# A change to a kernel

A Trainium2 kernel in Tile for eight cores. Each change is traced through the code before it is run; then its result is given, and at the end why.

## The kernel

This version passes the check below.

~~~python
from concourse import mybir
from concourse import bass
from concourse.replica_groups import get_dma_mask_from_physical
from concourse.libnrt import PhysicalAddress
from concourse.replica_groups import logical_to_physical_core_id
BF = mybir.dt.bfloat16
F32 = mybir.dt.float32
U32 = mybir.dt.uint32
AF = mybir.ActivationFunctionType
ALU = mybir.AluOpType
AX = mybir.AxisListType
ET = mybir.EngineType
N_ARMS = 128
def input_shard_spec():
    eight = ("core_a", "core_b", "hbm")
    return {"x": (eight, None, None), "cond_128": (eight, None)}
def kernel(tc, ins, outs):
    nc = tc.nc
    out = outs[0]
    x_in = ins["x"]
    W_in = ins["L0_ffn_W_base"]
    ps_space = bass.MemoryType.PSUM
    with (
        tc.tile_pool(name="sb", bufs=1) as sb,
        tc.tile_pool(name="tp", bufs=1, space=ps_space) as ps_tp,
        tc.tile_pool(name="xt", bufs=2, space=ps_space) as ps_xt,
        tc.tile_pool(name="sm", bufs=2, space=ps_space) as ps_sm,
        tc.tile_pool(name="op", bufs=3, space=ps_space) as ps_op,
    ):
        def T_(shape, dt, name):
            return sb.tile(shape, dt, name=name, tag=name)
        pieces = [(t, 256 * q, 256) for t, q in ((0, 0), (0, 1), (1, 0), (1, 1), (0, 2), (1, 2), (0, 3), (1, 3))]
        NP = len(pieces)
        mine = [T_([128, w], BF, f"mine{j}") for j, (_, _, w) in enumerate(pieces)]
        recv = [T_([128, 7, w], BF, f"recv{j}") for j, (_, _, w) in enumerate(pieces)]
        embT = T_([128, 4], BF, "embT")
        W0 = T_([128, 128], BF, "W0")
        W1 = T_([128, 128], BF, "W1")
        W2 = T_([128, 8], BF, "W2")
        rows = T_([128, 264], BF, "rows")
        wt = T_([128, 4, 64], BF, "wt")
        bk2 = T_([8, 2, 64], BF, "bk2")
        xs = T_([128, 2, 1024], BF, "xs")
        Gn = T_([128, 1024], BF, "Gn")
        Bn = T_([128, 8, 2, 64], BF, "Bn")
        Bl = T_([128, 8, 8, 8], BF, "Bl")
        wd = T_([128, 2, 1024], BF, "wd")
        WT0 = T_([128, 8, 256], BF, "WT0")
        wq = T_([96, 1024], BF, "wq")
        wmine = [T_([128, 256], BF, f"wmine{h}") for h in range(3)]
        every = [T_([128, 8, 256], BF, f"every{h}") for h in range(3)]
        ident = T_([128, 128], BF, "ident")
        ones = T_([128, 128], BF, "ones")
        iota8 = T_([128, 8], U32, "iota8")
        hs = T_([128, 2, 2, 64], BF, "hs")
        BD = T_([128, 2, 128], BF, "BD")
        Db = T_([128, 2, 128], BF, "Db")
        Bt = T_([128, 1024], BF, "Bt")
        xv = x_in[:, :, :].rearrange("(t b) i d -> (b i) t d", t=2)
        def dch(ap2d):
            return ap2d.rearrange("p (c m) -> p c m", c=8)
        with nc.allow_non_contiguous_dma(reason="small transposed loads"):
            nc.gpsimd.dma_start(out=embT[:], in_=ins["cond_128"][:, :].rearrange("b e -> e b"))
        with tc.collective(replica_groups=[list(range(8))], shared_outs=[r[:] for r in recv] + [e[:] for e in every], sems=NP + 4) as cc:
            with tc.manual_schedule(engines={ET.PE, ET.DVE, ET.Activation, ET.SP, ET.Pool}):
                nc.scalar.preload_act_table(AF.Gelu)
                nc.vector.memset(ident[:], 1.0)
                nc.vector.memset(ones[:], 1.0)
                nc.vector.memset(rows[:], 0.0)
                with nc.allow_non_contiguous_dma(reason="small transposed loads"):
                    pid = nc.scalar.partition_id()
                    wdv = W_in[0:256, :].rearrange("(u p) d -> p u d", u=2)
                    nc.sync.dma_start(out=W0[:], in_=ins["L0_cond_W0"][:, :])
                    nc.sync.dma_start(out=rows[0:1, 0:128], in_=ins["L0_cond_b0"][:].rearrange("(o k) -> o k", o=1))
                    nc.sync.dma_start(out=W1[:], in_=ins["L0_cond_W1"][:, :])
                    nc.sync.dma_start(out=W2[:], in_=ins["L0_cond_W2"][:, :])
                    nc.sync.dma_start(out=wt[:], in_=ins["L0_cond_weight"][:, :, :, :].rearrange("(t k) o i u -> (k o) t (i u)", t=4))
                    nc.sync.dma_start(out=xs[:, 0, :], in_=xv[:, 0])
                    nc.sync.dma_start(out=wd[:, :, 0:512], in_=wdv[:, :, 0:512])
                    nc.sync.dma_start(out=Gn[8:72, :], in_=ins["L0_ffn_A"][:, :, :].rearrange("e r d -> (e r) d"))
                    for h in range(3):
                        nc.scalar.dma_start(out=wq[32 * h:32 * h + 32, :], in_=W_in[256 * h + 256:256 * h + 512, :].rearrange("(r j) d -> r j d", r=8)[bass.ds(pid, 1)].rearrange("r j d -> (r j) d"))
                    nc.sync.dma_start(out=wd[:, :, 512:1024], in_=wdv[:, :, 512:1024])
                    nc.sync.dma_start(out=Bl[:].rearrange("p e l r -> p e (l r)"), in_=ins["L0_ffn_B"][:, :, :].rearrange("e (p l) r -> p e (l r)", l=8))
                    nc.sync.dma_start(out=xs[:, 1, :], in_=xv[:, 1])
                    nc.gpsimd.dma_start(out=rows[0:1, 128:256], in_=ins["L0_cond_b1"][:].rearrange("(o k) -> o k", o=1))
                    nc.gpsimd.dma_start(out=rows[0:1, 256:264], in_=ins["L0_cond_b2"][:].rearrange("(o k) -> o k", o=1))
                    nc.gpsimd.affine_select(out=ident[:], in_=ident[:], compare_op=ALU.is_equal, fill=0.0, base=0, pattern=[[-1, 128]], channel_multiplier=1)
                    nc.gpsimd.dma_start(out=Gn[0:8, :], in_=ins["L0_ffn_gate_W"][:, :])
                    nc.gpsimd.dma_start(out=bk2[:], in_=ins["L0_cond_bias_k"][:, :].unsqueeze(1).to_broadcast([8, 2, 64]))
                nc.gpsimd.iota(iota8[:], pattern=[[1, 8]], base=0, channel_multiplier=0, allow_small_or_imprecise_dtypes=True)
                nc.gpsimd.memset(BD[:], 0.0)
                def warm_up(k, n=1, m=128):
                    warm = ps_op.tile([128, 512], F32, name="warm", tag="op")
                    for _ in range(k):
                        nc.tensor.matmul(warm[:, 0:m * n].rearrange("p (a b) -> p a b", a=n), ones[:], ones[:, 0:m].unsqueeze(1).to_broadcast([128, n, m]), start=True, stop=True)
                dv, ac = nc.vector.tensor_copy, nc.scalar.copy
                h1 = T_([128, 4], BF, "h1")
                h2 = T_([128, 4], BF, "h2")
                warm_up(15)
                p1 = ps_sm.tile([128, 4], F32, name="p1", tag="sm")
                nc.tensor.matmul(p1[:], W0[:], embT[:], start=True, stop=False)
                nc.tensor.matmul(p1[:], rows[:, 0:128], ones[:, 0:4], start=False, stop=True)
                warm_up(5)
                nc.scalar.activation(h1[:], p1[:], AF.Gelu)
                p2 = ps_sm.tile([128, 4], F32, name="p2", tag="sm")
                nc.tensor.matmul(p2[:], W1[:], h1[:], start=True, stop=False)
                nc.tensor.matmul(p2[:], rows[:, 128:256], ones[:, 0:4], start=False, stop=True)
                warm_up(4)
                nc.scalar.activation(h2[:], p2[:], AF.Gelu)
                nc.scalar.preload_act_table(AF.Exp)
                lp = ps_sm.tile([128, 2, 8], F32, name="lp", tag="sm")
                for b in range(2):
                    for t in range(2):
                        nc.tensor.matmul(lp[64 * b:64 * b + 64, t, :], h2[:, 2 * t + b:2 * t + b + 1].to_broadcast([128, 64]), W2[:], start=(t == 0), stop=False)
                    nc.tensor.matmul(lp[64 * b:64 * b + 64], ones[:, 0:64], rows[:, 256:264].unsqueeze(1).to_broadcast([128, 2, 8]), start=False, stop=True)
                wkb = T_([128, 64, 8], BF, "wkb")
                bkT = T_([128, 8], F32, "bkT")
                wkp = ps_xt.tile([128, 4, 128], BF, name="wkp", tag="xp")
                wt2 = T_([128, 4, 2, 64], BF, "wt2")
                nc.vector.tensor_copy(wt2[:], wt[:].unsqueeze(2).to_broadcast([128, 4, 2, 64]))
                warm_up(4)
                for t in range(4):
                    nc.tensor.transpose(wkp[:, t, :], wt2[:, t].rearrange("p u i -> p (u i)"), ident[:])
                warm_up(4)
                mn = T_([128, 2], F32, "mn")
                ex = T_([128, 2, 8], BF, "ex")
                zs = T_([128, 2], F32, "zs")
                rz = T_([128, 2], F32, "rz")
                rzh = T_([128, 2], F32, "rzh")
                nc.vector.tensor_reduce(mn[:], lp[:], AX.X, ALU.max, negate=True)
                for t in range(2):
                    nc.scalar.activation(ex[:, t, :], lp[:, t, :], AF.Exp, bias=mn[:, t:t + 1], accum_out=zs[:, t:t + 1])
                dv(wkb[:].rearrange("p o (t k) -> p t k o", t=4), wkp[:].rearrange("p t (k o) -> p t k o", k=2))
                prod = T_([128, 2, 64, 8], BF, "prod")
                ag = T_([128, 2], F32, "ag")
                agj = T_([128, 2, 8], F32, "agj")
                def conv_mul(eng, t):
                    eng.tensor_tensor(prod[:, t], wkb[:], ex[:, t, :].unsqueeze(1).to_broadcast([128, 64, 8]), ALU.mult)
                def conv_sum(eng, t, fill=()):
                    p = prod[:, t]
                    for f in fill[0:1]:
                        f()
                    eng.tensor_tensor(p[:, :, 0:4], p[:, :, 0:4], p[:, :, 4:8], ALU.add)
                    for f in fill[1:2]:
                        f()
                    eng.tensor_tensor(p[:, :, 0:2], p[:, :, 0:2], p[:, :, 2:4], ALU.add)
                    for f in fill[2:3]:
                        f()
                    for b in range(2):
                        sl = slice(64 * b, 64 * b + 64)
                        eng.tensor_tensor(BD[sl, t, sl], p[sl, :, 0], p[sl, :, 1], ALU.add)
                def conv_ag(t):
                    nc.vector.scalar_tensor_tensor(agj[:, t, :], bkT[:], 1.0, ex[:, t, :], ALU.mult, ALU.mult, accum_out=ag[:, t:t + 1])
                def conv_db(t):
                    nc.vector.tensor_scalar(Db[:, t, :], ident[:], ag[:, t:t + 1], None, ALU.mult)
                GT = T_([128, 8, 72], BF, "GT")
                xT = T_([128, 2, 8, 128], BF, "xT")
                hsT = T_([128, 2, 128], BF, "hsT")
                ops = {}
                def conv_bias(t):
                    xps = []
                    for g in range(2):
                        xp = ps_xt.tile([128, 4, 128], F32, name="xp", tag="xp")
                        nc.tensor.matmul(xp[:], ones[:], Db[:, t, :].unsqueeze(1).to_broadcast([128, 4, 128]), start=True, stop=False)
                        xps.append(xp)
                    return xps
                def conv(t, xps, copies):
                    for g in range(2):
                        for c in range(4):
                            nc.tensor.matmul(xps[g][:, c, :], dch(xs[:, t])[:, 4 * g + c], BD[:, t, :], start=False, stop=(c == 3))
                        copies[g](xT[:, t, 4 * g:4 * g + 4, :], xps[g][:])
                def gate_mm(t):
                    lg = ps_sm.tile([128, 72], F32, name="lg", tag="sm")
                    for c in range(8):
                        nc.tensor.matmul(lg[:], xT[:, t, c, :], GT[:, c, :], start=(c == 0), stop=(c == 7))
                    return lg
                def gate(t, lg):
                    m8 = T_([128, 8], F32, f"m8{t}")
                    ix = T_([128, 8], U32, f"ix{t}")
                    nb = T_([128, 1], F32, f"nb{t}")
                    tg = T_([128, 8], F32, f"tg{t}")
                    eq = T_([128, 2, 8], F32, f"eq{t}")
                    wd = T_([128, 2, 8], F32, f"wd{t}")
                    nc.vector.max(m8[:], lg[:, 0:8])
                    nc.vector.tensor_scalar(nb[:], m8[:, 0:1], m8[:, 1:2], rzh[:, t:t + 1], ALU.add, ALU.mult)
                    nc.vector.max_index(ix[:], m8[:], lg[:, 0:8])
                    nc.scalar.activation(tg[:], lg[:, 0:8], AF.Tanh, bias=nb[:], scale=rz[:, t:t + 1])
                    nc.vector.tensor_tensor(eq[:], iota8[:].unsqueeze(1).to_broadcast([128, 2, 8]), ix[:, 0:2].unsqueeze(2).to_broadcast([128, 2, 8]), ALU.is_equal)
                    nc.vector.scalar_tensor_tensor(wd[:], tg[:].unsqueeze(1).to_broadcast([128, 2, 8]), 1.0, eq[:], ALU.add, ALU.mult)
                    nc.vector.tensor_tensor(
                        hs[:, t].rearrange("p j (e r) -> p j e r", e=8),
                        lg[:, 8:72].rearrange("p (e r) -> p e r", e=8).unsqueeze(1).to_broadcast([128, 2, 8, 8]),
                        wd[:].unsqueeze(3).to_broadcast([128, 2, 8, 8]),
                        ALU.mult,
                    )
                def gate_T(t):
                    hp = ps_sm.tile([128, 128], BF, name="hp", tag="sm")
                    nc.tensor.transpose(hp[:], hs[:, t].rearrange("p j f -> p (j f)"), ident[:])
                    dv(hsT[:, t, :], hp[:])
                def w_rhs(q, c):
                    return WT0[:, c, :] if q == 0 else every[q - 1][:, :, 32 * c:32 * c + 32]
                def main(j):
                    t, c0, w = pieces[j]
                    op = ps_op.tile([128, 256], F32, name="op", tag="op")
                    ops[j] = op
                    for c in range(8):
                        nc.tensor.matmul(op[:], xT[:, t, c, :], w_rhs(c0 // 256, c), start=(c == 0), stop=False)
                def finish(j):
                    t, c0, w = pieces[j]
                    nc.tensor.matmul(ops[j][:], hsT[:, t, :], Bt[:, c0:c0 + w], start=False, stop=True)
                    nc.vector.scalar_tensor_tensor(mine[j][:], ops[j][:], rz[:, t:t + 1], xs[:, t, c0:c0 + w], ALU.mult, ALU.add)
                def wd_T(g, pool, tag):
                    wp = pool.tile([128, 4, 2, 128], BF, name="wp", tag=tag)
                    for c in range(4):
                        for u in range(2):
                            nc.tensor.transpose(wp[:, c, u, :], wd[:, u, 512 * g + 128 * c:512 * g + 128 * c + 128], ident[:])
                    return wp
                def wd_out(eng, g, wp):
                    eng(WT0[:, 4 * g:4 * g + 4, :].rearrange("p c (u o) -> p c u o", u=2), wp[:])
                def send_w(h):
                    dv(wmine[h][:].rearrange("p (c j) -> p c j", c=8), wqp[:, :, 32 * h:32 * h + 32])
                    return cast_w(h)
                def cast_w(h):
                    winc = cc.remote_dma_broadcast_einops(every[h][:], wmine[h][:], remote_sem=cc.sems[NP + h], repeat="R p f -> S p R f")
                    cc.wait_inc(cc.sems[NP + h], winc, acquire=[every[h][:]])
                wp0 = wd_T(0, ps_tp, "tp")
                wd_out(ac, 0, wp0)
                bkp = ps_sm.tile([128, 8], F32, name="bkp", tag="sm")
                nc.tensor.matmul(bkp[:], bk2[:].rearrange("k u o -> k (u o)"), ident[0:8, 0:8], start=True, stop=True)
                gp = ps_sm.tile([128, 8, 72], BF, name="gp", tag="sm")
                for c in range(8):
                    nc.tensor.transpose(gp[:, c, :], dch(Gn[0:72, :])[:, c], ident[0:72, 0:72])
                conv_mul(nc.gpsimd, 1)
                conv_sum(nc.gpsimd, 1)
                conv_mul(nc.vector, 0)
                conv_sum(nc.vector, 0, [lambda: dv(bkT[:], bkp[:]), lambda: conv_ag(0), lambda: conv_db(0)])
                xp0 = conv_bias(0)
                dv(GT[:], gp[:])
                conv(0, xp0, [ac, dv])
                wqp = ps_op.tile([128, 8, 96], BF, name="wqp", tag="op")
                for c in range(8):
                    nc.tensor.transpose(wqp[:, c, :], wq[:, 128 * c:128 * c + 128], ident[0:96, 0:96])
                send_w(0)
                wp1 = wd_T(1, ps_op, "op")
                wd_out(ac, 1, wp1)
                nc.vector.reciprocal(rz[:], zs[:])
                nc.vector.tensor_scalar(rzh[:], rz[:], -0.5, None, ALU.mult)
                lg0 = gate_mm(0)
                send_w(1)
                for u in range(2):
                    dv(Bn[:, :, u].rearrange("p l (e r) -> p l e r", e=8), Bl[:].rearrange("p e l r -> p l e r"))
                gate(0, lg0)
                bp = ps_tp.tile([128, 8, 128], BF, name="bp", tag="tp")
                for l in range(8):
                    nc.tensor.transpose(bp[:, l, :], Bn[:, l].rearrange("p u f -> p (u f)"), ident[:])
                ac(Bt[:].rearrange("p (o l) -> p l o", l=8), bp[:])
                main(0)
                gate_T(0)
                finish(0)
                dv(wmine[2][:].rearrange("p (c j) -> p c j", c=8), wqp[:, :, 64:96])
                conv_ag(1)
                conv_db(1)
                xp1 = conv_bias(1)
                conv(1, xp1, [ac, ac])
                main(1)
                finish(1)
                lg1 = gate_mm(1)
                gate(1, lg1)
                main(2)
                gate_T(1)
                finish(2)
                main(3)
                finish(3)
            ov = out[:, :, :].flatten().rearrange("(r t p c) -> r t p c", r=8, t=2, p=128)
            def sends(arm, js, last=False):
                rank = arm.logical % 8
                base = arm.logical - rank
                if rank:
                    dst = PhysicalAddress.from_phys(logical_to_physical_core_id(base, arm.node_id_4), node_id=arm.node_id_4)
                    mask = get_dma_mask_from_physical(arm.pa.phys, dst.phys)
                    for j in js:
                        cc.remote_dma(recv[j][:, rank - 1, :], mine[j][:], remote_sem=cc.sems[j], local_sem=cc.sems[NP + 3], pid=dst.pnc, routing_id=dst.rid, dma_engine_mask=mask)
                    if last:
                        cc.wait_inc(cc.sems[NP + 3], NP * mask.bit_count(), acquire_for_writing=[m[:] for m in mine], block_collective=True)
                    return
                for j in js:
                    t, c0, w = pieces[j]
                    nc.gpsimd.dma_start(out=ov[0, t, :, c0:c0 + w], in_=mine[j][:])
                if last:
                    inc = 0
                    for r in range(1, 8):
                        src = logical_to_physical_core_id(base + r, arm.node_id_4)
                        inc += get_dma_mask_from_physical(src, arm.pa.phys).bit_count()
                    cc.wait_entry_barrier(synchronizes=[r[:] for r in recv])
                    for j, (t, c0, w) in enumerate(pieces):
                        cc.wait_inc(cc.sems[j], inc, acquire=[recv[j][:]])
                        nc.sync.dma_start(out=ov[1:8, t, :, c0:c0 + w].rearrange("r p c -> p r c"), in_=recv[j][:])
            for arm in tc.SwitchCoreId([ET.Pool], n=N_ARMS):
                sends(arm, (0, 1))
            with tc.manual_schedule(engines={ET.PE, ET.DVE, ET.Activation, ET.SP, ET.Pool}):
                cast_w(2)
                for j in range(4, 8):
                    main(j)
                    finish(j)
            for arm in tc.SwitchCoreId([ET.Pool, ET.SP], n=N_ARMS):
                sends(arm, range(2, 8), last=True)
~~~

## The check

Each version is built for the chip and then run in the instruction-level simulator with its race detector on. The run must end, and the outputs must be finite and agree with the reference within bounds. A version can fail by a data race, a semaphore race, a deadlock, NaN or inf, wrong values, a read of memory that it has not written, or a refusal by the build. The simulator fills memory that was never written with NaN and refuses most reads of bytes that still belong to an earlier tile. Tile gives a tile its slot at its first write; tiles of one tag take their slots in the order in which the code first writes them, while other ready work may be reordered; a deadlock over slots is found when the kernel is built.

## Change 1, to the kernel above

~~~diff
--- before.py
+++ after.py
@@ -37,12 +37,13 @@
         W0 = T_([128, 128], BF, "W0")
         W1 = T_([128, 128], BF, "W1")
         W2 = T_([128, 8], BF, "W2")
-        rows = T_([128, 264], BF, "rows")
+        rows = T_([128, 8], BF, "rows")
         wt = T_([128, 4, 64], BF, "wt")
-        bk2 = T_([8, 2, 64], BF, "bk2")
+        bkc = T_([128, 4], BF, "bkc")
+        b0 = T_([128, 1], BF, "b0")
+        b1 = T_([128, 1], BF, "b1")
         xs = T_([128, 2, 1024], BF, "xs")
         Gn = T_([128, 1024], BF, "Gn")
-        Bn = T_([128, 8, 2, 64], BF, "Bn")
         Bl = T_([128, 8, 8, 8], BF, "Bl")
         wd = T_([128, 2, 1024], BF, "wd")
         WT0 = T_([128, 8, 256], BF, "WT0")
@@ -52,15 +53,11 @@
         ident = T_([128, 128], BF, "ident")
         ones = T_([128, 128], BF, "ones")
         iota8 = T_([128, 8], U32, "iota8")
-        hs = T_([128, 2, 2, 64], BF, "hs")
         BD = T_([128, 2, 128], BF, "BD")
-        Db = T_([128, 2, 128], BF, "Db")
-        Bt = T_([128, 1024], BF, "Bt")
+        Bt = T_([64, 1024], BF, "Bt")
         xv = x_in[:, :, :].rearrange("(t b) i d -> (b i) t d", t=2)
         def dch(ap2d):
             return ap2d.rearrange("p (c m) -> p c m", c=8)
-        with nc.allow_non_contiguous_dma(reason="small transposed loads"):
-            nc.gpsimd.dma_start(out=embT[:], in_=ins["cond_128"][:, :].rearrange("b e -> e b"))
         with tc.collective(replica_groups=[list(range(8))], shared_outs=[r[:] for r in recv] + [e[:] for e in every], sems=NP + 4) as cc:
             with tc.manual_schedule(engines={ET.PE, ET.DVE, ET.Activation, ET.SP, ET.Pool}):
                 nc.scalar.preload_act_table(AF.Gelu)
@@ -68,26 +65,25 @@
                 nc.vector.memset(ones[:], 1.0)
                 nc.vector.memset(rows[:], 0.0)
                 with nc.allow_non_contiguous_dma(reason="small transposed loads"):
-                    pid = nc.scalar.partition_id()
                     wdv = W_in[0:256, :].rearrange("(u p) d -> p u d", u=2)
                     nc.sync.dma_start(out=W0[:], in_=ins["L0_cond_W0"][:, :])
-                    nc.sync.dma_start(out=rows[0:1, 0:128], in_=ins["L0_cond_b0"][:].rearrange("(o k) -> o k", o=1))
+                    nc.sync.dma_start(out=embT[:], in_=ins["cond_128"][:, :].rearrange("b e -> e b"))
+                    nc.sync.dma_start(out=b0[:], in_=ins["L0_cond_b0"][:].rearrange("(k o) -> k o", o=1))
                     nc.sync.dma_start(out=W1[:], in_=ins["L0_cond_W1"][:, :])
                     nc.sync.dma_start(out=W2[:], in_=ins["L0_cond_W2"][:, :])
+                    nc.sync.dma_start(out=rows[0:1, :], in_=ins["L0_cond_b2"][:].rearrange("(o k) -> o k", o=1))
                     nc.sync.dma_start(out=wt[:], in_=ins["L0_cond_weight"][:, :, :, :].rearrange("(t k) o i u -> (k o) t (i u)", t=4))
+                    nc.sync.dma_start(out=wd[:, :, 0:512], in_=wdv[:, :, 0:512])
                     nc.sync.dma_start(out=xs[:, 0, :], in_=xv[:, 0])
-                    nc.sync.dma_start(out=wd[:, :, 0:512], in_=wdv[:, :, 0:512])
                     nc.sync.dma_start(out=Gn[8:72, :], in_=ins["L0_ffn_A"][:, :, :].rearrange("e r d -> (e r) d"))
-                    for h in range(3):
-                        nc.scalar.dma_start(out=wq[32 * h:32 * h + 32, :], in_=W_in[256 * h + 256:256 * h + 512, :].rearrange("(r j) d -> r j d", r=8)[bass.ds(pid, 1)].rearrange("r j d -> (r j) d"))
                     nc.sync.dma_start(out=wd[:, :, 512:1024], in_=wdv[:, :, 512:1024])
                     nc.sync.dma_start(out=Bl[:].rearrange("p e l r -> p e (l r)"), in_=ins["L0_ffn_B"][:, :, :].rearrange("e (p l) r -> p e (l r)", l=8))
                     nc.sync.dma_start(out=xs[:, 1, :], in_=xv[:, 1])
-                    nc.gpsimd.dma_start(out=rows[0:1, 128:256], in_=ins["L0_cond_b1"][:].rearrange("(o k) -> o k", o=1))
-                    nc.gpsimd.dma_start(out=rows[0:1, 256:264], in_=ins["L0_cond_b2"][:].rearrange("(o k) -> o k", o=1))
+                    nc.gpsimd.dma_start(out=b1[:], in_=ins["L0_cond_b1"][:].rearrange("(k o) -> k o", o=1))
                     nc.gpsimd.affine_select(out=ident[:], in_=ident[:], compare_op=ALU.is_equal, fill=0.0, base=0, pattern=[[-1, 128]], channel_multiplier=1)
                     nc.gpsimd.dma_start(out=Gn[0:8, :], in_=ins["L0_ffn_gate_W"][:, :])
-                    nc.gpsimd.dma_start(out=bk2[:], in_=ins["L0_cond_bias_k"][:, :].unsqueeze(1).to_broadcast([8, 2, 64]))
+                    nc.gpsimd.dma_start(out=bkc[:], in_=ins["L0_cond_bias_k"][:, :].rearrange("(t k) o -> (k o) t", k=2))
+                pid = nc.scalar.partition_id()
                 nc.gpsimd.iota(iota8[:], pattern=[[1, 8]], base=0, channel_multiplier=0, allow_small_or_imprecise_dtypes=True)
                 nc.gpsimd.memset(BD[:], 0.0)
                 def warm_up(k, n=1, m=128):
@@ -97,114 +93,108 @@
                 dv, ac = nc.vector.tensor_copy, nc.scalar.copy
                 h1 = T_([128, 4], BF, "h1")
                 h2 = T_([128, 4], BF, "h2")
-                warm_up(15)
+                warm_up(19)
                 p1 = ps_sm.tile([128, 4], F32, name="p1", tag="sm")
-                nc.tensor.matmul(p1[:], W0[:], embT[:], start=True, stop=False)
-                nc.tensor.matmul(p1[:], rows[:, 0:128], ones[:, 0:4], start=False, stop=True)
-                warm_up(5)
-                nc.scalar.activation(h1[:], p1[:], AF.Gelu)
+                nc.tensor.matmul(p1[:], W0[:], embT[:], start=True, stop=True)
+                warm_up(4)
+                nc.scalar.activation(h1[:], p1[:], AF.Gelu, bias=b0[:])
+                nc.scalar.dma_start(
+                    out=wq[:],
+                    in_=W_in[:, :].rearrange("(h r j) d -> r h j d", h=4, r=8)[bass.ds(pid, 1), 1:4].rearrange("r h j d -> (r h) j d"),
+                )
                 p2 = ps_sm.tile([128, 4], F32, name="p2", tag="sm")
-                nc.tensor.matmul(p2[:], W1[:], h1[:], start=True, stop=False)
-                nc.tensor.matmul(p2[:], rows[:, 128:256], ones[:, 0:4], start=False, stop=True)
+                nc.tensor.matmul(p2[:], W1[:], h1[:], start=True, stop=True)
                 warm_up(4)
-                nc.scalar.activation(h2[:], p2[:], AF.Gelu)
+                nc.scalar.activation(h2[:], p2[:], AF.Gelu, bias=b1[:])
                 nc.scalar.preload_act_table(AF.Exp)
-                lp = ps_sm.tile([128, 2, 8], F32, name="lp", tag="sm")
-                for b in range(2):
-                    for t in range(2):
-                        nc.tensor.matmul(lp[64 * b:64 * b + 64, t, :], h2[:, 2 * t + b:2 * t + b + 1].to_broadcast([128, 64]), W2[:], start=(t == 0), stop=False)
-                    nc.tensor.matmul(lp[64 * b:64 * b + 64], ones[:, 0:64], rows[:, 256:264].unsqueeze(1).to_broadcast([128, 2, 8]), start=False, stop=True)
-                wkb = T_([128, 64, 8], BF, "wkb")
-                bkT = T_([128, 8], F32, "bkT")
-                wkp = ps_xt.tile([128, 4, 128], BF, name="wkp", tag="xp")
-                wt2 = T_([128, 4, 2, 64], BF, "wt2")
-                nc.vector.tensor_copy(wt2[:], wt[:].unsqueeze(2).to_broadcast([128, 4, 2, 64]))
-                warm_up(4)
-                for t in range(4):
-                    nc.tensor.transpose(wkp[:, t, :], wt2[:, t].rearrange("p u i -> p (u i)"), ident[:])
-                warm_up(4)
-                mn = T_([128, 2], F32, "mn")
-                ex = T_([128, 2, 8], BF, "ex")
-                zs = T_([128, 2], F32, "zs")
+                I2 = T_([128, 64, 8], BF, "I2")
+                nc.vector.tensor_tensor(I2[:], ident[:, 0:64].unsqueeze(2).to_broadcast([128, 64, 8]), ident[:, 64:128].unsqueeze(2).to_broadcast([128, 64, 8]), ALU.add)
+                W2d = T_([128, 3, 4], BF, "W2d")
+                b2d = T_([128, 3, 4], BF, "b2d")
+                for d, q in ((W2d, W2), (b2d, rows)):
+                    dv(d[:, 0:2], q[:].rearrange("p (t k) -> p k t", k=2))
+                    dv(d[:, 2], q[:].rearrange("p (t k) -> p k t", k=2)[:, 0])
+                lp = ps_sm.tile([128, 4, 2, 4], F32, name="lp", tag="sm")
+                for u in range(2):
+                    for b in range(4):
+                        nc.tensor.matmul(lp[64 * u:64 * u + 64, b], h2[:, b:b + 1].to_broadcast([128, 64]), W2d[:, u:u + 2], start=(b == 0), stop=False)
+                    nc.tensor.matmul(lp[64 * u:64 * u + 64].rearrange("p b k t -> p b (k t)"), ones[:, 0:64], b2d[:, u:u + 2].rearrange("p k t -> p (k t)").unsqueeze(1).to_broadcast([128, 4, 8]), start=False, stop=True)
+                warm_up(8)
+                mn = T_([128, 4], F32, "mn")
+                ls = T_([128, 4, 8], F32, "ls")
+                ex = T_([128, 2, 4, 4], BF, "ex")
+                zs = T_([128, 4], F32, "zs")
                 rz = T_([128, 2], F32, "rz")
                 rzh = T_([128, 2], F32, "rzh")
-                nc.vector.tensor_reduce(mn[:], lp[:], AX.X, ALU.max, negate=True)
-                for t in range(2):
-                    nc.scalar.activation(ex[:, t, :], lp[:, t, :], AF.Exp, bias=mn[:, t:t + 1], accum_out=zs[:, t:t + 1])
-                dv(wkb[:].rearrange("p o (t k) -> p t k o", t=4), wkp[:].rearrange("p t (k o) -> p t k o", k=2))
-                prod = T_([128, 2, 64, 8], BF, "prod")
-                ag = T_([128, 2], F32, "ag")
-                agj = T_([128, 2, 8], F32, "agj")
-                def conv_mul(eng, t):
-                    eng.tensor_tensor(prod[:, t], wkb[:], ex[:, t, :].unsqueeze(1).to_broadcast([128, 64, 8]), ALU.mult)
-                def conv_sum(eng, t, fill=()):
-                    p = prod[:, t]
-                    for f in fill[0:1]:
-                        f()
-                    eng.tensor_tensor(p[:, :, 0:4], p[:, :, 0:4], p[:, :, 4:8], ALU.add)
-                    for f in fill[1:2]:
-                        f()
-                    eng.tensor_tensor(p[:, :, 0:2], p[:, :, 0:2], p[:, :, 2:4], ALU.add)
-                    for f in fill[2:3]:
-                        f()
+                lpv = lp[:].rearrange("p b k t -> p b (k t)")
+                nc.vector.tensor_reduce(mn[:], lpv, AX.X, ALU.max, negate=True)
+                nc.vector.tensor_tensor(ls[:], lpv, mn[:].unsqueeze(2).to_broadcast([128, 4, 8]), ALU.add)
+                nc.scalar.activation(ex[:], ls[:].rearrange("p b (k t) -> p k b t", k=2), AF.Exp)
+                S = [T_([128, 64, 8], BF, f"S{t}") for t in range(2)]
+                bag = [ps_sm.tile([128, 256], F32, name="bag", tag="sm") for t in range(2)]
+                agr = T_([128, 2, 128], BF, "agr")
+                def mix(t):
+                    nc.vector.tensor_tensor(S[t][:], I2[:], ex[:, 0, 2 * t:2 * t + 2, :].rearrange("p b t -> p (b t)").unsqueeze(1).to_broadcast([128, 64, 8]), ALU.mult)
+                def mix_mm(t):
+                    for b in range(2):
+                        for k in range(4):
+                            nc.tensor.matmul(bag[t][64 * b:64 * b + 64, 64 * b:64 * b + 64], wt[:, k, :], S[t][:, :, 4 * b + k], start=(k == 0), stop=(k == 3))
+                    for k in range(4):
+                        nc.tensor.matmul(bag[t][:, 128:256].rearrange("p (b o) -> p b o", b=2), bkc[:, k:k + 1].to_broadcast([128, 128]), S[t][:].rearrange("p o (b k) -> p k b o", k=4)[:, k], start=(k == 0), stop=(k == 3))
+                def mix_out(t):
                     for b in range(2):
                         sl = slice(64 * b, 64 * b + 64)
-                        eng.tensor_tensor(BD[sl, t, sl], p[sl, :, 0], p[sl, :, 1], ALU.add)
-                def conv_ag(t):
-                    nc.vector.scalar_tensor_tensor(agj[:, t, :], bkT[:], 1.0, ex[:, t, :], ALU.mult, ALU.mult, accum_out=ag[:, t:t + 1])
-                def conv_db(t):
-                    nc.vector.tensor_scalar(Db[:, t, :], ident[:], ag[:, t:t + 1], None, ALU.mult)
+                        dv(BD[sl, t, sl], bag[t][sl, sl])
+                    nc.vector.tensor_scalar(agr[:, t, :], bag[t][:, 128:256], 1.0 / 128, None, ALU.mult)
                 GT = T_([128, 8, 72], BF, "GT")
                 xT = T_([128, 2, 8, 128], BF, "xT")
-                hsT = T_([128, 2, 128], BF, "hsT")
+                hT = T_([64, 2, 128], F32, "hT")
+                hsT = T_([64, 2, 128], BF, "hsT")
                 ops = {}
-                def conv_bias(t):
-                    xps = []
+                def conv(t, copies):
                     for g in range(2):
                         xp = ps_xt.tile([128, 4, 128], F32, name="xp", tag="xp")
-                        nc.tensor.matmul(xp[:], ones[:], Db[:, t, :].unsqueeze(1).to_broadcast([128, 4, 128]), start=True, stop=False)
-                        xps.append(xp)
-                    return xps
-                def conv(t, xps, copies):
-                    for g in range(2):
                         for c in range(4):
-                            nc.tensor.matmul(xps[g][:, c, :], dch(xs[:, t])[:, 4 * g + c], BD[:, t, :], start=False, stop=(c == 3))
-                        copies[g](xT[:, t, 4 * g:4 * g + 4, :], xps[g][:])
+                            nc.tensor.matmul(xp[:, c, :], dch(xs[:, t])[:, 4 * g + c], BD[:, t, :], start=(c == 0), stop=False)
+                        nc.tensor.matmul(xp[:], ones[:], agr[:, t, :].unsqueeze(1).to_broadcast([128, 4, 128]), start=False, stop=True)
+                        copies[g](xT[:, t, 4 * g:4 * g + 4, :], xp[:])
                 def gate_mm(t):
-                    lg = ps_sm.tile([128, 72], F32, name="lg", tag="sm")
+                    lg = ps_sm.tile([128, 8], F32, name="lg", tag="sm")
                     for c in range(8):
-                        nc.tensor.matmul(lg[:], xT[:, t, c, :], GT[:, c, :], start=(c == 0), stop=(c == 7))
-                    return lg
-                def gate(t, lg):
+                        nc.tensor.matmul(lg[:], xT[:, t, c, :], GT[:, c, 0:8], start=(c == 0), stop=(c == 7))
+                    hp = ps_sm.tile([64, 128], F32, name="hp", tag="sm")
+                    for c in range(8):
+                        nc.tensor.matmul(hp[:], GT[:, c, 8:72], xT[:, t, c, :], start=(c == 0), stop=(c == 7))
+                    return lg, hp
+                def gate(t, lg, hp, fill=lambda: None):
                     m8 = T_([128, 8], F32, f"m8{t}")
                     ix = T_([128, 8], U32, f"ix{t}")
                     nb = T_([128, 1], F32, f"nb{t}")
                     tg = T_([128, 8], F32, f"tg{t}")
                     eq = T_([128, 2, 8], F32, f"eq{t}")
-                    wd = T_([128, 2, 8], F32, f"wd{t}")
-                    nc.vector.max(m8[:], lg[:, 0:8])
+                    wg = T_([128, 2, 8], BF, f"wg{t}")
+                    nc.vector.max(m8[:], lg[:])
                     nc.vector.tensor_scalar(nb[:], m8[:, 0:1], m8[:, 1:2], rzh[:, t:t + 1], ALU.add, ALU.mult)
-                    nc.vector.max_index(ix[:], m8[:], lg[:, 0:8])
-                    nc.scalar.activation(tg[:], lg[:, 0:8], AF.Tanh, bias=nb[:], scale=rz[:, t:t + 1])
+                    nc.vector.max_index(ix[:], m8[:], lg[:])
+                    nc.scalar.activation(tg[:], lg[:], AF.Tanh, bias=nb[:], scale=rz[:, t:t + 1])
                     nc.vector.tensor_tensor(eq[:], iota8[:].unsqueeze(1).to_broadcast([128, 2, 8]), ix[:, 0:2].unsqueeze(2).to_broadcast([128, 2, 8]), ALU.is_equal)
-                    nc.vector.scalar_tensor_tensor(wd[:], tg[:].unsqueeze(1).to_broadcast([128, 2, 8]), 1.0, eq[:], ALU.add, ALU.mult)
-                    nc.vector.tensor_tensor(
-                        hs[:, t].rearrange("p j (e r) -> p j e r", e=8),
-                        lg[:, 8:72].rearrange("p (e r) -> p e r", e=8).unsqueeze(1).to_broadcast([128, 2, 8, 8]),
-                        wd[:].unsqueeze(3).to_broadcast([128, 2, 8, 8]),
-                        ALU.mult,
-                    )
-                def gate_T(t):
-                    hp = ps_sm.tile([128, 128], BF, name="hp", tag="sm")
-                    nc.tensor.transpose(hp[:], hs[:, t].rearrange("p j f -> p (j f)"), ident[:])
-                    dv(hsT[:, t, :], hp[:])
+                    ac(hT[:, t, :], hp[:])
+                    fill()
+                    nc.vector.scalar_tensor_tensor(wg[:], tg[:].unsqueeze(1).to_broadcast([128, 2, 8]), 1.0, eq[:], ALU.add, ALU.mult)
+                    return wg
+                def gate_T(t, wg):
+                    wp = ps_sm.tile([64, 128], F32, name="wgp", tag="sm")
+                    for k in range(2):
+                        nc.tensor.matmul(wp[:], wg[:, k, :].unsqueeze(2).to_broadcast([128, 8, 8]), ident[:], start=(k == 0), stop=(k == 1))
+                    nc.vector.tensor_tensor(hsT[:, t, :], hT[:, t, :], wp[:], ALU.mult)
                 def w_rhs(q, c):
                     return WT0[:, c, :] if q == 0 else every[q - 1][:, :, 32 * c:32 * c + 32]
-                def main(j):
+                def main(j, cs=range(8)):
                     t, c0, w = pieces[j]
-                    op = ps_op.tile([128, 256], F32, name="op", tag="op")
-                    ops[j] = op
-                    for c in range(8):
+                    if 0 in cs:
+                        ops[j] = ps_op.tile([128, 256], F32, name="op", tag="op")
+                    op = ops[j]
+                    for c in cs:
                         nc.tensor.matmul(op[:], xT[:, t, c, :], w_rhs(c0 // 256, c), start=(c == 0), stop=False)
                 def finish(j):
                     t, c0, w = pieces[j]
@@ -224,51 +214,51 @@
                 def cast_w(h):
                     winc = cc.remote_dma_broadcast_einops(every[h][:], wmine[h][:], remote_sem=cc.sems[NP + h], repeat="R p f -> S p R f")
                     cc.wait_inc(cc.sems[NP + h], winc, acquire=[every[h][:]])
+                mix(0)
+                mix(1)
                 wp0 = wd_T(0, ps_tp, "tp")
                 wd_out(ac, 0, wp0)
-                bkp = ps_sm.tile([128, 8], F32, name="bkp", tag="sm")
-                nc.tensor.matmul(bkp[:], bk2[:].rearrange("k u o -> k (u o)"), ident[0:8, 0:8], start=True, stop=True)
-                gp = ps_sm.tile([128, 8, 72], BF, name="gp", tag="sm")
+                mix_mm(0)
+                mix_mm(1)
+                mix_out(0)
+                gp = ps_op.tile([128, 8, 72], BF, name="gp", tag="op")
                 for c in range(8):
                     nc.tensor.transpose(gp[:, c, :], dch(Gn[0:72, :])[:, c], ident[0:72, 0:72])
-                conv_mul(nc.gpsimd, 1)
-                conv_sum(nc.gpsimd, 1)
-                conv_mul(nc.vector, 0)
-                conv_sum(nc.vector, 0, [lambda: dv(bkT[:], bkp[:]), lambda: conv_ag(0), lambda: conv_db(0)])
-                xp0 = conv_bias(0)
-                dv(GT[:], gp[:])
-                conv(0, xp0, [ac, dv])
+                mix_out(1)
+                ac(GT[:], gp[:])
+                conv(0, [ac, dv])
+                nc.vector.tensor_reduce(zs[:], ex[:].rearrange("p k b t -> p b k t"), AX.XY, ALU.add)
+                for b in range(2):
+                    nc.vector.reciprocal(rz[64 * b:64 * b + 64, :], zs[64 * b:64 * b + 64, :].rearrange("p (t b) -> p b t", b=2)[:, b])
+                nc.vector.tensor_scalar(rzh[:], rz[:], -0.5, None, ALU.mult)
                 wqp = ps_op.tile([128, 8, 96], BF, name="wqp", tag="op")
                 for c in range(8):
                     nc.tensor.transpose(wqp[:, c, :], wq[:, 128 * c:128 * c + 128], ident[0:96, 0:96])
                 send_w(0)
+                lg0, hp0 = gate_mm(0)
                 wp1 = wd_T(1, ps_op, "op")
-                wd_out(ac, 1, wp1)
-                nc.vector.reciprocal(rz[:], zs[:])
-                nc.vector.tensor_scalar(rzh[:], rz[:], -0.5, None, ALU.mult)
-                lg0 = gate_mm(0)
+                WTv = WT0[:, 4:8, :].rearrange("p c (u o) -> p c u o", u=2)
+                ac(WTv[:, 0:2], wp1[:, 0:2])
+                bp = ps_tp.tile([64, 8, 128], BF, name="bp", tag="tp")
+                for l in range(8):
+                    nc.tensor.transpose(bp[:, l, :], Bl[:, :, l, :], ident[:])
+                Btv = Bt[:].rearrange("p (o l) -> p l o", l=8)
+                wg0 = gate(0, lg0, hp0, lambda: dv(Btv[:, :, 0:64], bp[:, :, 0:64]))
+                ac(WTv[:, 2:4], wp1[:, 2:4])
+                main(0, range(6))
+                gate_T(0, wg0)
                 send_w(1)
-                for u in range(2):
-                    dv(Bn[:, :, u].rearrange("p l (e r) -> p l e r", e=8), Bl[:].rearrange("p e l r -> p l e r"))
-                gate(0, lg0)
-                bp = ps_tp.tile([128, 8, 128], BF, name="bp", tag="tp")
-                for l in range(8):
-                    nc.tensor.transpose(bp[:, l, :], Bn[:, l].rearrange("p u f -> p (u f)"), ident[:])
-                ac(Bt[:].rearrange("p (o l) -> p l o", l=8), bp[:])
-                main(0)
-                gate_T(0)
+                main(0, range(6, 8))
                 finish(0)
                 dv(wmine[2][:].rearrange("p (c j) -> p c j", c=8), wqp[:, :, 64:96])
-                conv_ag(1)
-                conv_db(1)
-                xp1 = conv_bias(1)
-                conv(1, xp1, [ac, ac])
+                ac(Btv[:, :, 64:128], bp[:, :, 64:128])
+                conv(1, [ac, ac])
                 main(1)
                 finish(1)
-                lg1 = gate_mm(1)
-                gate(1, lg1)
+                lg1, hp1 = gate_mm(1)
+                wg1 = gate(1, lg1, hp1)
                 main(2)
-                gate_T(1)
+                gate_T(1, wg1)
                 finish(2)
                 main(3)
                 finish(3)
~~~

### Trace

1. Hunks in order.
- Buffers: `rows` shrinks to [128,8]; `bkc`, `b0`, `b1` are new; `bk2`, `Bn`, `hs`, `Db` go; `Bt` has 64 partitions.
- Loads: `embT` and b2 move to SP, b0/b1 become columns, and `wq` becomes one ACT DMA issued after the first Gelu.
- Front end: Gelu takes bias operands; `I2`, `W2d`, `b2d`, `ls` are new; `lp` is [128,4,2,4].
- Mixing: `S`, `bag` (tag `sm`) and `agr` replace `prod`/`wkb`/`Db`; the conv bias matmul is now last.
- Gate: `lg` is [128,8]; `hp` and `wgp` are [64,128] in `sm`.
- Schedule: `gp` moves to tag `op`, `main(0)` is split, and `Bt` is filled in halves.

2. Logits. For u=0, b=0 writes lp[0:64,0] with start, clearing the bank's bits in quadrants 0 and 1. The Trainium skill's PSUM page gives that zero region. b=1..3 then find clear bits and overwrite, and the bias matmul covers all 32 columns with set bits and adds. u=1 touches quadrants 2 and 3 only. `rows` is zeroed, then row 0 is loaded, so ones.T @ b2d gives b2. Expert index is 2t+k. Partitions 0-63 hold k=(0,1) and 64-127 hold k=(1,0), so `ex[:,0]` always carries the partition's own k.

3. Does the mix rebuild the kernel? `wt` has partition k*64+o and slot t, i.e. expert 2t+k. `I2[p,o]` is 1 where p mod 64 = o. S[0][p,o,4b+k] is that times ex[p,0,b,k], so bag[i,o] sums both halves over four k: 8 experts, in [i,o] layout as `BD` was. For t=1 the slice `2 * t:2 * t + 2` takes batches 2 and 3, matching `(t b)` in `xv`. The values agree.

4. Bias and `bag` bits. Block b=0 uses quadrants 0-1, block b=1 quadrants 2-3; the third group starts over all quadrants, columns 128:256. It clears earlier bits, but those groups are finished and data stays. Every partition of bag[:,128:256] holds the same bias row; `1.0 / 128` and the ones matmul over 128 partitions restore it. In `conv`, c=0 clears, c=1..3 overwrite, and the last matmul adds over 512 columns, one bank.

5. Softmax denominators. `zs` sums k and t per batch in fp32; both halves contain all eight experts. rz[64b:64b+64,t] takes zs column 2t+b through `"p (t b) -> p b t"`. Reading and writing start on the same partition.

6. Could tag `sm` (2 slots) lock? First writes: p1 A, p2 B, lp A, bag0 B, bag1 A, lg0 B, hp0 A, wgp0 B, lg1 A, hp1 B, wgp1 A. bag1 needs lp's last read, the `ls` add, which precedes `mix(0)` on DVE and depends on no later PE work. lg0 needs `mix_out(0)`; hp0 needs `mix_out(1)`, both ahead of the conv copies. wgp0 needs `max_index` and Tanh on lg0. lg1 needs `ac(hT...)` and hp1 needs the `hsT` product; each sits earlier on its engine. No cycle.

7. Tag `op` (3 slots): warm tiles, gp, wqp, wp1, op0, op1, op2. op0 takes gp's slot after `ac(GT[:], gp[:])`; op1 takes wp1's slot after wp1's second ACT copy, which comes before `gate_T(0)`. op2 takes op0's slot after finish(0). Tags tp and xt: bp follows `wd_out(ac, 0, wp0)`; conv(1) follows conv(0)'s copies. 1+2+2+3 = 8 banks, and each tile is at most 2048 bytes. These orders are all satisfiable.

8. `main(0, range(6))` reads WT0 chunks 0-5: 0-3 from wp0, 4-5 from `ac(WTv[:, 0:2], ...)`; 6-7 come from the second copy before `range(6, 8)`. `start` occurs only at c=0 and `ops[0]` is made there. finish(0..3) read Bt columns below 512, which is `Btv[:, :, 0:64]` (o*8+l ≤ 511); the other half is written before the later pieces use it.

9. Gate algebra. wgp[(e r),tok] is wg[tok,0,e]+wg[tok,1,e] via `ident`; times hT it gives one 64-row factor. The former version held 128 rows with `Bt` doubled, so the sum is equal. Bl[:, :, l, :] transposes to (e r) by p, matching the 64 partitions of `Bt`. The multiply has one PSUM input. DVE `max_index` and ACT Tanh share lg's bank, as do halves of `bp` read by DVE and ACT; Tile serializes same-bank pairs from two engines within a tensor.

10. Operand legality. `b0`/`b1` are bf16 [128,1] biases on ScalarE. The skill's ScalarE pages allow per-partition pointer operands but do not state a dtype for them. Stationary operands `wg[:, k, :].unsqueeze(2).to_broadcast([128, 8, 8])` and `Bl[:, :, l, :]` have two free dims; an operand is a start plus step/count pairs, so hardware can encode them. The builder's shape test is not printed.

11. The `wq` DMA: output [96,1024], input [1,3,32,1024] merged to [3,32,1024]. Row order h*32+j equals the three former loads' order, 98,304 elements on each side. Is the rank difference refused? No line shows a check; only the r dim of count 1 is merged with h. This stays the main build doubt. Dtype: b2 and `cond_128` move from the Pool queue to SP; a cast would need SWDGE. The input dtypes are not printed, but x, W0 and b0 already reach bf16 tiles through SP, which points to bf16 inputs.

12. Removed waits. The wq wait travels with the new DMA to its PE transposes, tracked as a tile dependency. Send and collective semaphores are untouched: `send_w(0)`, `send_w(1)` and the later `cast_w(2)` still occur once each, and `wmine[2]` is filled before the first arm.

13. Weighing. Values, slots, bits and semaphores close. The riskiest new access is the `wq` load, whose element order and count agree with the transposes' `wq[:, 128 * c:128 * c + 128]`; builder refusal over ranks or the bf16 bias remains possible but rests on unseen rules. The forecast is a pass.

Verdict before the run: it passes the check (chance of passing: 72 in 100).

### Result

The version was refused by the build.

~~~text
AssertionError: matmul: the stationary operand (lhsT) lowers to [[512, 128], [64, 8], [1, 8]], which must be a [K, M] pattern with exactly one free dimension (got 3 dims including the partition dim); slice or rearrange lhsT so its free dims merge (the compiler back end: "RHS AP can only have one free dimension")
~~~

## Trying a fix

The message rejects a stationary operand with partition step 512 and free dims [64, 8] and [1, 8]. `Bl` has 8*8*8 = 512 elements per partition. In `nc.tensor.transpose(bp[:, l, :], Bl[:, :, l, :], ident[:])` the fixed `l` leaves e at step 64 and r at step 1. These cannot merge, because a merge needs e at step 8. The change set this off by dropping `Bn`, whose copy had packed each `l`. The same slip follows in `gate_T`: `wg[:, k, :].unsqueeze(2).to_broadcast([128, 8, 8])` is stationary with steps 1 and 0. A repair must supply one packed run of 64 columns to both. A single, undoubled `Bn` and an expanded `wx` do so in SBUF and keep the 64-row `Bt` and the transposed gate. Step 10 considered both operands but let them through.

~~~diff
--- before.py
+++ after.py
@@ -46,4 +46,5 @@
         Gn = T_([128, 1024], BF, "Gn")
         Bl = T_([128, 8, 8, 8], BF, "Bl")
+        Bn = T_([128, 8, 64], BF, "Bn")
         wd = T_([128, 2, 1024], BF, "wd")
         WT0 = T_([128, 8, 256], BF, "WT0")
@@ -182,9 +183,11 @@
                     fill()
                     nc.vector.scalar_tensor_tensor(wg[:], tg[:].unsqueeze(1).to_broadcast([128, 2, 8]), 1.0, eq[:], ALU.add, ALU.mult)
-                    return wg
+                    wx = T_([128, 2, 64], BF, f"wx{t}")
+                    dv(wx[:].rearrange("p k (e r) -> p (k e) r", e=8), wg[:].rearrange("p k e -> p (k e)").unsqueeze(2).to_broadcast([128, 16, 8]))
+                    return wx
                 def gate_T(t, wg):
                     wp = ps_sm.tile([64, 128], F32, name="wgp", tag="sm")
                     for k in range(2):
-                        nc.tensor.matmul(wp[:], wg[:, k, :].unsqueeze(2).to_broadcast([128, 8, 8]), ident[:], start=(k == 0), stop=(k == 1))
+                        nc.tensor.matmul(wp[:], wg[:, k, :], ident[:], start=(k == 0), stop=(k == 1))
                     nc.vector.tensor_tensor(hsT[:, t, :], hT[:, t, :], wp[:], ALU.mult)
                 def w_rhs(q, c):
@@ -240,7 +243,8 @@
                 WTv = WT0[:, 4:8, :].rearrange("p c (u o) -> p c u o", u=2)
                 ac(WTv[:, 0:2], wp1[:, 0:2])
+                dv(Bn[:].rearrange("p l (e r) -> p l e r", e=8), Bl[:].rearrange("p e l r -> p l e r"))
                 bp = ps_tp.tile([64, 8, 128], BF, name="bp", tag="tp")
                 for l in range(8):
-                    nc.tensor.transpose(bp[:, l, :], Bl[:, :, l, :], ident[:])
+                    nc.tensor.transpose(bp[:, l, :], Bn[:, l, :], ident[:])
                 Btv = Bt[:].rearrange("p (o l) -> p l o", l=8)
                 wg0 = gate(0, lg0, hp0, lambda: dv(Btv[:, :, 0:64], bp[:, :, 0:64]))
~~~

Both stationary operands become 64 adjacent columns, with the same (e r) order and the same bf16 values. `Bn` adds 1024 bytes per partition and each `wx` 256. The new DVE copies wait only for the `Bl` load or for `wg`, so no slot cycle appears. Tracing had already got past the earlier lines, the `wq` load among them. A later fault in `main`, the sends or the simulated values could still be hidden; a pass is more likely. Chance of passing: 79 in 100.

The patched version passed the check.

The run confirms that the patched version builds and passes in the simulator; it was not run on a chip. The patch cures both operands for the check. It gives up feeding `Bl` and the `wg` broadcast straight to the PE. The `wg` refusal was not tested alone. The try's "must supply one packed run of 64 columns" is stricter than the rule: the message asks for one free dim, which need not be packed, and the passing version keeps `h2[:, b:b + 1].to_broadcast([128, 64])`, a stationary operand with one free dim of step 0. The forecast's "wait only for the `Bl` load or for `wg`" is false: in DVE order the `Bn` copy also follows `send_w(0)`, which waits for the `wqp` transposes.

## Why change 1 failed

The rule is the build's own and comes from the message: outside the DoubleRow modes, the stationary operand of a matmul must lower to one partition dim and exactly one free dim. A transpose falls under it, because its data is the stationary operand. Before the change, `Bn[:, l].rearrange("p u f -> p (u f)")` met the rule, and `hs[:, t].rearrange("p j f -> p (j f)")` met it for the gate.

The broadcast of `wg` broke the same rule. Its refusal was likely hidden because `gate_T(0, wg0)` comes after the `bp` loop.

On a chip. The build refuses this version, so no program exists and nothing reaches a chip.

The trace in hindsight. Step 10 went wrong. It counted "two free dims" in both operands, then argued that "an operand is a start plus step/count pairs, so hardware can encode them". It noted that the builder's shape test was not printed, yet went on as if encodability were enough; the message sets a narrower limit. Step 11 called the `wq` load the main build doubt and step 13 named it the riskiest access, although the patched version keeps that load unchanged and passes. Neither step carried these operands forward.

The printed code gave the hint. The kernel before the change flattened its multi-dim stationary operands: `hs[:, t].rearrange("p j f -> p (j f)")`, `wt2[:, t].rearrange("p u i -> p (u i)")`, `bk2[:].rearrange("k u o -> k (u o)")`, and it made a copy into `Bn`. In its matmuls, multi-dim broadcasts that cannot merge appeared only as moving operands.

Step 9 checked the values of the `Bl` transpose without its pattern. The slot order in step 6 and the expert indexing in steps 2 and 3 recount correctly.

To carry over. When a change removes a staging copy and feeds a sliced or broadcast view directly to a matmul or transpose, write out the lhsT's step and count pairs and check that its free dims merge into exactly one.
